# A change to a kernel

A Trainium2 kernel in Tile. Each change is traced through the code before it is run; then its result is given, and at the end why.

## The inputs

From the reference program:

~~~python
kernel_name = 'mk_adaln_d2_jaxref_r8_7e34f6'
~~~

The reference program's inputs, by name, type and shape:

~~~text
L0_attn_x: float32 [8, 256, 128]
L0_attn_W_qkv: float32 [128, 384]
L0_attn_b_qkv: float32 [384]
L0_attn_W_out: float32 [128, 128]
L0_attn_b_out: float32 [128]
L0_ffn_Wfc_s: float32 [128, 512]
L0_ffn_bfc_s: float32 [512]
L0_ffn_Wproj_s: float32 [512, 128]
L0_ffn_bproj_s: float32 [128]
L0_ffn_Wr: float32 [128, 8]
L0_ffn_Wfc: float32 [8, 128, 512]
L0_ffn_bfc: float32 [8, 512]
L0_ffn_Wproj: float32 [8, 512, 128]
L0_ffn_bproj: float32 [8, 128]
L0_c: float32 [8, 128]
L0_wmod: float32 [128, 768]
L1_attn_w_q: float32 [16, 64, 128]
L1_attn_w_k: float32 [16, 64, 128]
L1_attn_w_v: float32 [16, 64, 128]
L1_attn_w_o: float32 [128, 1024]
L1_ffn_gate_w: float32 [128, 16]
L1_ffn_gate_b: float32 [16]
L1_ffn_shared_wg: float32 [128, 64]
L1_ffn_shared_wu: float32 [128, 64]
L1_ffn_shared_wd: float32 [64, 128]
L1_ffn_experts_wg: float32 [16, 128, 64]
L1_ffn_experts_wu: float32 [16, 128, 64]
L1_ffn_experts_wd: float32 [16, 64, 128]
L1_c: float32 [8, 128]
L1_wmod: float32 [128, 768]
~~~

## The kernel

This version passes the check below. Parts that the changes do not touch are left out, as marked.

~~~python
import math
from contextlib import ExitStack
import concourse.bass as bass
import concourse.tile as tile
from concourse import mybir
from concourse.masks import make_causal_mask, make_identity
from concourse._compat import with_exitstack
F32 = mybir.dt.float32
BF16 = mybir.dt.bfloat16
I32 = mybir.dt.int32
AF = mybir.ActivationFunctionType
ALU = mybir.AluOpType
AX = mybir.AxisListType
P = 128
B, S = 8, 256
NT = B * S
TW = 512
# ... lines 18 to 25 left out
MASKED = -1e30
# ... lines 27 to 30 left out
WF, WB, WPK = FC * P, 2 * FC * P, 2 * FC * P + FC
R_MIN, R_MAX = 1e-30, 1e20
@with_exitstack
def general_path(ctx: ExitStack, tc: tile.TileContext, i: dict, out: bass.AP):
    nc = tc.nc
    const = ctx.enter_context(tc.tile_pool(name="const", bufs=1))
# ... lines 37 to 39 left out
    small = ctx.enter_context(tc.tile_pool(name="small", bufs=4))
# ... lines 41 to 69 left out
    w0p = l0.enter_context(tc.tile_pool(name="w0", bufs=1))
# ... lines 71 to 73 left out
    wout = load(w0p, "wout", nc.gpsimd)
    bout = load(w0p, "bout", nc.gpsimd)
    ident = const.tile([P, P], F32, name="ident")
# ... lines 77 to 81 left out
    eps = const.tile([P, 1], F32, name="eps")
# ... lines 83 to 106 left out
    def modulation(n):
        sc = small.tile([P, B], F32, tag="sc", name=f"sc{n}")
# ... lines 109 to 112 left out
        md = const.tile([P, 6, B], F32, tag=f"md{n}", name=f"md{n}")
# ... lines 114 to 126 left out
    md = [modulation(n) for n in range(2)]
    def layernorm(w, m, ks, kc, tag):
# ... lines 129 to 143 left out
        nt_ps = ps_b([P, TW], f"nt{tag}")
# ... lines 145 to 152 left out
    def batch_cols(tiles, b):
        return tiles[b * S // TW][:, bass.ds(b * S % TW, S)]
    def attention(pool, dh, project, scores, finish, layer):
        state = {}
        def stage_scores(b, g, part):
# ... lines 158 to 163 left out
            sc = ps_a([P, nh, nk], f"sc{tag}")
# ... lines 165 to 175 left out
        def stage_transpose(b, g, part):
# ... lines 177 to 181 left out
            pt = pool.tile([P, 4, P], F32, tag="pt", bufs=3, name=f"pt{tag}")
            evacuate(pt, tp)
            state["pt", b, g, part] = pt
        def stage_values(b, g, part):
            pt = state.pop(("pt", b, g, part))
# ... lines 187 to 274 left out
    with tc.tile_pool(name="at0", bufs=2) as ap0:
# ... lines 276 to 304 left out
        def finish0(b, osb):
            tp = ps_b([P, 2, P], f"ot0_{b}")
            for j in range(2):
                nc.tensor.transpose(tp[:, j, :], osb[:, j].rearrange("p n d -> p (n d)"), ident)
            aT = ap0.tile([P, S], F32, tag="aT", name=f"aT0_{b}")
            nc.vector.tensor_scalar(aT, tp.rearrange("p j t -> p (j t)"), bqkv[:, 2:3], None, ALU.add)
            y = ps_d([P, S], f"y0_{b}")
            nc.tensor.matmul(out=y, lhsT=wout, rhs=aT, start=True, stop=True)
            t = ap0.tile([P, S], F32, tag="t", name=f"t0_{b}")
            nc.vector.tensor_scalar(t, y, bout, md[0][:, 2, b : b + 1], ALU.add, ALU.mult)
            xb = batch_cols(x, b)
            nc.vector.tensor_tensor(xb, xb, t, ALU.add)
# ... lines 317 to 321 left out
    with tc.tile_pool(name="ff0", bufs=2) as fp0, tc.tile_pool(name="rt0", bufs=1) as rp0:
# ... lines 323 to 374 left out
    with tc.tile_pool(name="at1", bufs=2) as ap1:
# ... lines 376 to 406 left out
        def scores1(sc, b, head, part):
            nk = sc.shape[2]
            for k in range(sc.shape[1] // 2):
                c = head // 2 + k
                pair = sc[:, 2 * k : 2 * k + 2, :]
# ... lines 412 to 416 left out
        def finish1(b, osb):
            aT = ap1.tile([P, NC1, S], F32, tag="aT", name=f"aT1_{b}")
            for c in range(0, NC1, 2):
                tp = ps_b([P, 2, S], f"ot1_{b}_{c}")
                for k in range(2):
                    for j in range(2):
                        src = osb[:, j, 2 * (c + k) : 2 * (c + k) + 2, :].rearrange("p n d -> p (n d)")
                        nc.tensor.transpose(tp[:, k, bass.ts(j, P)], src, ident)
# ... lines 425 to 428 left out
            xb = batch_cols(x, b)
            nc.vector.scalar_tensor_tensor(xb, y, md[1][:, 2, b : b + 1], xb, ALU.mult, ALU.add)
        attention(ap1, D1, project1, scores1, finish1, 1)
    for w in range(NW):
        layernorm(w, md[1], 3, 4, f"1b{w}")
    with tc.tile_pool(name="ff1", bufs=3) as fp1, tc.tile_pool(name="rt1", bufs=1) as rp1:
        lg = router_logits(w1["gate_w"], E1, "1")
        pr = rp1.tile([P, NTT, E1], F32, name="pr1")
        nc.vector.tensor_tensor(pr, lg, gate_b.unsqueeze(1).to_broadcast([P, NTT, E1]), ALU.add)
        nc.scalar.activation(pr, pr, AF.Sigmoid)
        gates1 = top2_weights(rp1, pr, E1, "1")
        NP = E1 // 2
# ... lines 441 to 455 left out
        def ffn1_project(w, p, a):
# ... lines 457 to 460 left out
            if p == NP:
                t = fp1.tile([P, TW], F32, tag="t", name=f"tf1_{w}")
                nc.vector.tensor_tensor(t, h[w], outs[w], ALU.add)
                for j in range(TW // S):
                    b = w * (TW // S) + j
                    xb = batch_cols(x, b)
                    nc.vector.scalar_tensor_tensor(
                        xb, t[:, bass.ts(j, S)], md[1][:, 5, b : b + 1], xb, ALU.mult, ALU.add
                    )
                ot = ps_b([P, TW // P, P], f"ot_{w}")
                for j in range(TW // P):
                    nc.tensor.transpose(ot[:, j, :], x[w][:, bass.ts(j, P)], ident)
# ... lines 473 to 482 left out
def fast_path(ctx: ExitStack, tc: tile.TileContext, i: dict, out: bass.AP, bad: bass.AP):
    nc = tc.nc
    const = ctx.enter_context(tc.tile_pool(name="const", bufs=1))
# ... lines 486 to 488 left out
    small = ctx.enter_context(tc.tile_pool(name="small", bufs=4))
# ... lines 490 to 493 left out
    w0p = l0.enter_context(tc.tile_pool(name="w0", bufs=1))
    ap0 = l0.enter_context(tc.tile_pool(name="at0", bufs=2))
    pp_scope = ExitStack()
    pp = pp_scope.enter_context(tc.tile_pool(name="ps0", bufs=2, space=bass.MemoryType.PSUM))
# ... lines 498 to 503 left out
    TT = TW // P
# ... lines 505 to 508 left out
    cT = [load(const, "c0", nc.sync)]
# ... lines 510 to 512 left out
    cT.append(load(const, "c1", nc.sync))
# ... lines 514 to 516 left out
    wout = load(w0p, "wout", nc.sync)
    load_x(1)
    wmod.append(load(w0p, "wmod1", nc.sync))
# ... lines 520 to 523 left out
    ident = const.tile([P, P], F32, name="ident")
    make_identity(nc, ident)
    eps = const.tile([P, 1], F32, name="eps")
    nc.vector.memset(eps, EPS)
    minus_half = const.tile([P, 1], F32, name="minus_half")
    nc.vector.memset(minus_half, -0.5)
    nc.vector.memset(good, 1.0)
    allb = const.tile([P, P], BF16, name="allb")
    nc.vector.memset(allb, 1.0)
    hm = const.tile([P, H], F32, name="hm")
    nc.gpsimd.memset(hm, 1.0)
    for base, cm, step in ((0, 1, -D0), (D0 - 1, -1, D0)):
        nc.gpsimd.affine_select(
            out=hm, in_=hm, compare_op=ALU.is_ge, fill=0.0, base=base,
            pattern=[[step, H]], channel_multiplier=cm,
        )
    vm = [ap0.tile([P, 2, H // 2, 64], F32, tag=f"vm{n}", bufs=1, name=f"vm{n}") for n in range(3)]
    def clear_vm(n):
        nc.gpsimd.memset(vm[n], 0.0)
# ... lines 543 to 553 stand in the diff
        nc.gpsimd.iota(ints[:, 64:], pattern=[[0, 1]], base=0, channel_multiplier=1)
        nc.gpsimd.tensor_copy(nums, ints)
        nc.gpsimd.tensor_scalar(rank, num[:, :E1], -1.0, float(E1), ALU.mult, ALU.add)
        nc.gpsimd.memset(before, 1.0)
# ... lines 558 to 563 stand in the diff
            channel_multiplier=0,
        )
    load_x(2)
    load_x(3)
    wr = load(w0p, "wr", nc.sync)
    w1 = {n: load(w1p, n, nc.sync) for n in ("wq1", "wk1", "wv1")}
    wsh = load(w0p, "wsh", nc.sync)
    bp32 = w0p.tile([P, TT, P], F32, name="bp32")
    wds1 = w1p.tile([P, P], F32, name="wds1")
    gate_b = w1p.tile([P, E1], F32, name="gate_b")
    GB, GA, SB, CB, BG, SA, CA = range(7)
    md = [const.tile([P, 7, B], F32, tag=f"md{n}", name=f"md{n}") for n in range(2)]
    silu_c = []
# ... lines 577 to 582 stand in the diff
            nc.tensor.matmul(
                out=mp[:, what, :], lhsT=wmod[n][:, bass.ts(k, P)], rhs=silu_c[n], start=True, stop=True
            )
        m = md[n]
        nc.vector.tensor_copy(m[:, SA:, :], mp[:, SA:, :])
# ... lines 588 to 593 stand in the diff
            neg = small.tile([P, B], F32, tag="neg", name=f"neg{n}{k}")
            sign = small.tile([P, B], F32, tag="sign", name=f"sign{n}{k}")
            g = m[:, k, :]
            nc.vector.tensor_scalar(neg, g, -1.0, None, ALU.mult)
            nc.vector.tensor_scalar(sign, g, 0.0, 2.0, ALU.is_ge, ALU.mult)
# ... lines 599 to 604 stand in the diff
        nc.tensor.transpose(rp, m.rearrange("p k b -> p (k b)"), ident)
        rows = small.tile([7 * B, P], F32, tag="mrows", bufs=2, name=f"mrows{n}")
        nc.vector.tensor_copy(rows, rp)
        rd = dram.tile([7, B, P], F32, name=f"mrd{n}")
        nc.sync.dma_start(out=rd.rearrange("k b p -> (k b) p"), in_=rows)
        return rd
    def spread(t, rd, first, n):
# ... lines 612 to 616 left out
    def layernorm_steps(w, m, ks, kc, tag, ps_, tokens=None):
        measure, normalise, modulate = layernorm_parts(w, m, ks, kc, tag, ps_, tokens)
        def both():
            measure()
            normalise()
        return [both, modulate]
    def layernorm_parts(w, m, ks, kc, tag, ps_, tokens=None, tiles=range(TT)):
# ... lines 624 to 626 left out
        def measure():
            st = small.tile([P, nt, 6], F32, tag="st", name=f"st{tag}")
            mv = small.tile([P, nt, 2], F32, tag="mv", name=f"mv{tag}")
            for k, j in enumerate(tiles):
# ... lines 631 to 633 left out
            rstd = small.tile([P, nt, 1], F32, tag="rstd", name=f"rstd{tag}")
            if by_power:
                nc.vector.tensor_scalar(rstd, mv[:, :, 1:2], EPS, None, ALU.add)
                nc.gpsimd.tensor_tensor(rstd, rstd, minus_half.unsqueeze(1).to_broadcast([P, nt, 1]), ALU.pow)
            kept.extend((mv, rstd))
        def normalise():
            rstd, mv = kept.pop(), kept.pop()
            if not by_power:
                nc.scalar.activation(rstd, mv[:, :, 1:2], AF.Sqrt, bias=eps)
                nc.vector.reciprocal(rstd, rstd)
            xn = lnp.tile([P, nt, P], F32, tag="xn", name=f"xn{tag}")
            for k, j in enumerate(tiles):
                nc.vector.tensor_scalar(
                    xn[:, k, :], x[w][:, j, :], mv[:, k, 0:1], rstd[:, k, :], ALU.subtract, ALU.mult
                )
            kept.append(xn)
        def modulate():
            xn = kept[0]
            nt_ps = ps_([P, nt * P], f"nt{tag}")
            for k in range(nt):
# ... lines 654 to 659 stand in the diff
                )
            if tokens:
                tokens(w, xn)
        return [measure, normalise, modulate]
    def of_batches(rows, w):
        return rows[:, bass.ts(w, 2), :].unsqueeze(2).to_broadcast([P, 2, 2, P])
# ... lines 666 to 670 left out
    def batch_cols(tiles, b):
        return tiles[b * S // TW][:, bass.ds(b * S % TW, S)]
# ... lines 673 to 678 left out
    def causal(pt):
        nc.gpsimd.affine_select(
            out=pt, in_=pt, compare_op=ALU.is_ge, fill=0.0, base=0,
            pattern=[[0, pt.shape[1]], [1, P]], channel_multiplier=-1,
        )
# ... lines 684 to 690 left out
    def top2(*args):
        for step in top2_steps(*args):
            pass
    def top2_steps(pool, p, s12, best, tag, out_of_it=-4.0):
        shape = list(p.shape)
        ne = shape[2]
        rk = rank[:, E1 - ne :].unsqueeze(1).to_broadcast(shape)
# ... lines 698 to 700 left out
        for k in range(2):
            src = p if k == 0 else work
            nc.vector.tensor_reduce(best[:, :, k : k + 1], src, AX.X, ALU.max)
            nc.vector.tensor_tensor(eq, src, best[:, :, k : k + 1].to_broadcast(shape), ALU.is_equal)
            nc.vector.tensor_tensor(eq, eq, rk, ALU.mult)
            nc.vector.tensor_reduce(top, eq, AX.X, ALU.max)
            nc.vector.tensor_tensor(s12[:, :, k, :], rk, top.to_broadcast(shape), ALU.is_equal)
            if k == 0:
                nc.vector.scalar_tensor_tensor(work, s12[:, :, 0, :], out_of_it, p, ALU.mult, ALU.add)
                yield
    class Sorted:
        def __init__(self, pool, tag, ne, nt, nd):
# ... lines 713 to 720 left out
            self.yidx = pool.tile([P, nt, 2], I32, name=f"yidx{tag}")
            self.rowi = pool.tile([P, nd], I32, name=f"rowi{tag}")
            self.widx = pool.tile([P, nd], I32, name=f"widx{tag}")
# ... lines 724 to 732 left out
        def clear(self, zero):
            m = zero.shape[1]
            self.fill = nc.sync.dma_start(
                out=self.xs.rearrange("(p a) c -> p (a c)", p=P).rearrange("p (n m) -> p n m", m=m),
                in_=zero.unsqueeze(1).to_broadcast([P, self.ne * self.cap // m, m]),
            ).ins
            self.scatters = []
        def place(self, *args):
            for _ in self.place_steps(*args):
                pass
        def place_steps(self, first, nt, tokens, ps_):
# ... lines 744 to 755 left out
            yield
            rk = ps_(shape, f"rk{self.tag}_{n}")
            nc.tensor.matmul(out=rk, lhsT=before, rhs=m, start=True, stop=False)
            for k in range(1, nt):
                nc.tensor.matmul(out=rk, lhsT=allb, rhs=mz[:, 3 - k : 3 - k + nt, :], start=False, stop=False)
            nc.tensor.matmul(out=rk, lhsT=allb, rhs=seen.unsqueeze(1).to_broadcast(shape), start=False, stop=True)
            at = self.tmp(shape, "at")
            nc.vector.tensor_tensor(at, rk, self.region.unsqueeze(1).to_broadcast(shape), ALU.add)
            pick = self.tmp([P, nt, 2, ne], "pick")
            nc.vector.tensor_tensor(pick, s, at.unsqueeze(2).to_broadcast([P, nt, 2, ne]), ALU.mult)
            slot = self.slot[:, bass.ds(first, nt)]
            nc.vector.tensor_reduce(slot, pick, AX.X, ALU.add)
            idx = self.tmp([P, nt, 2], "idx", I32)
            nc.vector.tensor_copy(idx, slot)
            for j in range(nt):
                for k in range(2):
                    yield
                    self.apart(nc.gpsimd.indirect_dma_start(
                        out=self.xs[:, :], out_offset=bass.IndirectOffsetOnAxis(ap=idx[:, j, k : k + 1], axis=0),
                        in_=tokens()[:, j, :], in_offset=None,
                    ).ins)
        def apart(self, ins):
            group = f"scatters{self.tag}"
            if len(self.scatters) + 1 < 2 * self.nt:
                if self.scatters:
                    tc.declare_no_dep(ins, group=group, reason="different rows")
                    tc.add_manual_dep(ins, self.fill.name, WAIT, reason="rows are cleared first")
# ... lines 783 to 786 left out
            self.scatters.append(ins)
        def tables(self, *args):
            for _ in self.tables_steps(*args):
                pass
        def tables_steps(self, ps_, rows):
# ... lines 792 to 800 left out
            nc.vector.tensor_tensor(
                more, cnt.unsqueeze(2).to_broadcast([P, ne, nm]), steps.unsqueeze(1).to_broadcast([P, ne, nm]),
# ... lines 803 to 808 left out
            nc.vector.tensor_tensor(
                t8, lower[:, :ne, :ne], nmore.rearrange("p e o -> p o e").to_broadcast([P, ne, ne]), ALU.mult
# ... lines 811 to 814 left out
            nc.vector.scalar_tensor_tensor(
                begin, first_r, float(-P), self.region.unsqueeze(1), ALU.mult, ALU.add
# ... lines 817 to 819 left out
            nc.vector.tensor_tensor(
                on_, tiles.unsqueeze(2).to_broadcast([P, nd, ne]), first_r.to_broadcast([P, nd, ne]), ALU.is_ge
# ... lines 822 to 824 left out
            nc.vector.tensor_tensor(on_, on_, begin.to_broadcast([P, nd, ne]), ALU.mult)
# ... lines 826 to 833 left out
            if rows:
# ... lines 835 to 839 left out
            yield
# ... lines 841 to 845 left out
            nc.vector.tensor_tensor(
                picks, s12, self.region.unsqueeze(1).unsqueeze(1).to_broadcast(shape), ALU.mult
            )
            nc.vector.tensor_reduce(q, picks, AX.X, ALU.add)
            yield
            jump = once([P, 1, ne], "jump")
            nc.vector.tensor_scalar(jump, self.region.unsqueeze(1), -float(P) / cap, None, ALU.mult)
            nc.vector.scalar_tensor_tensor(jump, first_r, float(P), jump, ALU.mult, ALU.add)
            nc.vector.tensor_scalar(jump, jump, float((ne - 1) * P), None, ALU.add)
            nc.vector.tensor_tensor(picks, s12, jump.unsqueeze(1).to_broadcast(shape), ALU.mult)
            jumps = once([P, nt, 2], "jumps")
            nc.vector.tensor_reduce(jumps, picks, AX.X, ALU.add)
            yield
# ... lines 859 to 886 left out
    measure, normalise, modulate = layernorm_parts(0, md[0], SA, CA, "0a0", ps_ln)
    measure()
    modulation(0)
    jm = ap0.tile([P, 4], F32, bufs=1, name="jm")
    nc.vector.tensor_reduce(jm, hm.rearrange("p (g j) -> p j g", j=4), AX.X, ALU.add)
    nc.vector.tensor_scalar(jm, jm, 1.0 / math.sqrt(D0), None, ALU.mult)
    normalise()
# ... lines 894 to 900 stand in the diff
        hb = batch_cols(h, b)
        qk = ps_ln([P, 2, S], f"qk0_{b}")
        for k in range(2):
            nc.tensor.matmul(out=qk[:, k, :], lhsT=wqkv[:, bass.ts(k, P)], rhs=hb, start=True, stop=True)
        qm = ap0.tile([P, 4, S], F32, tag="qm", name=f"qm0_{b}")
        k = ap0.tile([P, S], F32, tag="k", name=f"k0_{b}")
        nc.scalar.activation(k, qk[:, 1, :], AF.Identity, bias=bqkv[:, 1:2])
        for j in range(4):
            nc.scalar.activation(
                qm[:, j, :], qk[:, 0, :], AF.Identity, bias=jb[:, j : j + 1], scale=jm[:, j : j + 1]
            )
        st0["qk", b] = qm, k
    def project_v0(b):
        hb = batch_cols(h, b)
# ... lines 915 to 919 left out
        nc.vector.tensor_tensor(
            vm[b % 3].rearrange("p k a (m c) -> p k (a m) c", m=2)[:, :, :, 0:D0],
            vp.rearrange("p k (h d) -> p k h d", d=D0),
            bv.rearrange("p (h d) -> p h d", d=D0).unsqueeze(1).to_broadcast([P, 2, H, D0]), ALU.add,
        )
    def scores0(b, u, between):
        qm, k = st0["qk", b]
        pt = ap0.tile([P, 4, 512], F32, tag="pt", bufs=4, name=f"pt0_{b}_{u}")
        cols = bass.ts(u // 2, P)
        for half in range(2):
            sc = pp.tile([P, 2, 512], F32, tag="s", name=f"sc0_{b}_{u}_{half}")
            for n in range(2):
                r = bass.ts(2 * half + n, 32)
# ... lines 933 to 946 stand in the diff
        st0["pt", b, u] = pt
    def values0(b, u):
        v = vm[b % 3]
        pt = st0.pop(("pt", b, u))
        if u == 0:
            st0["o", b] = pp.tile([P, 2, S], F32, tag="o", name=f"o0_{b}")
        o = st0["o", b]
        for n in range(2 if u < 2 else 4):
            j = 2 * u + n if u < 2 else n
            for g in range(4):
                q = bass.ds(0, S) if u < 2 else bass.ds(P, P)
                nc.tensor.matmul(
                    out=o[bass.ts(g, 32), j // 2, q], lhsT=v[:, u // 2, 2 * g + j // 2, bass.ds(24 * (j % 2), 32)],
                    rhs=pt[:, g, bass.ts(n, S if u < 2 else P)],
                    start=(u == 0 and n == 0), stop=(u == 2 and n == 3), skip_group_check=True,
                )
    def normalise0(b):
        o = st0.pop(("o", b))
        ot = ap0.tile([P, 2, S // 32, 32], F32, tag="ot", bufs=1, name=f"ot0_{b}")
        nc.vector.transpose(ot.rearrange("p s k c -> p (s k c)"), o.rearrange("p s q -> p (s q)"))
        r = rs0[:, b]
        nc.vector.reciprocal(r, ot[:, :, :, 16:18])
        at = ap0.tile([P, S // 32, 2, 2, D0], F32, tag="t", name=f"at0_{b}")
        for s in range(2):
            nc.vector.tensor_tensor(
                at[:, :, s], ot[:, s, :, 0:16].rearrange("p k (m d) -> p k m d", m=2),
                r[:, s].unsqueeze(3).to_broadcast([P, S // 32, 2, D0]), ALU.mult,
            )
        aT = ap0.tile([P, S], F32, tag="aT", name=f"aT0_{b}")
        nc.vector.transpose(aT, at.rearrange("p k s m d -> p (k s m d)"))
        st0["aT", b] = aT
    def add_bias(w):
        nc.vector.tensor_tensor(by_batch(x[w]), by_batch(x[w]), of_batches(mdb0[:, BG - 1], w), ALU.add)
    def finish0(b):
        aT = st0.pop(("aT", b))
        xb = batch_tokens(b)
        shape = [P, 2, P]
        y = ps_ln(shape, f"y0_{b}")
        for j in range(2):
            nc.tensor.matmul(
                out=y[:, j, :], lhsT=aT[:, bass.ts(j, P)], rhs=mdb0[:, GA - 1, b, :], start=True, stop=True
            )
# ... lines 989 to 995 stand in the diff
    def norm0(bs):
        kept = []
        name = f"0b{bs[0]}"
        def tokens():
            ht = tokens0[bs] = ap0.tile([P, 2 * bs[1], P], F32, tag="ht", bufs=2, name=f"ht{name}")
            nc.gpsimd.tensor_tensor(by_batch(ht), by_batch(kept[0]), rows_of_span(mdb0[:, CB - 1], bs), ALU.mult)
            nc.gpsimd.tensor_tensor(by_batch(ht), by_batch(ht), rows_of_span(mdb0[:, SB - 1], bs), ALU.add)
        first = 2 * (bs[0] % 2)
        return [
            *layernorm_parts(
                bs[0] // 2, md[0], SB, CB, name, ps_ln, lambda w, xn: kept.append(xn),
                range(first, first + 2 * bs[1]),
            ),
            tokens,
        ]
    def route0(bs):
        nt = 2 * bs[1]
        first = 2 * bs[0]
        ts = bass.ds(first, nt)
        name = f"0_{bs[0]}"
        shape = [P, nt, E0]
        lg = ps_ln(shape, f"lg{name}")
        for j in range(nt):
            c = bass.ts((first + j) % TT, P)
            nc.tensor.matmul(out=lg[:, j, :], lhsT=h[bs[0] // 2][:, c], rhs=wr, start=True, stop=True)
        s = z0.s12[:, ts]
        yield from top2_steps(ap0, lg, s, g12[:, ts], name, -1e30)
        yield from z0.place_steps(first, nt, lambda: tokens0[bs], ps_ln)
    def gates0(first, nt):
        ts = bass.ds(first, nt)
        g = g12[:, ts]
        name = f"g0_{first}"
        th = ap0.tile([P, nt, 1], F32, tag="red", name=f"th{name}")
        nc.vector.tensor_tensor(th, g[:, :, 0:1], g[:, :, 1:2], ALU.subtract)
        nc.scalar.activation(th, th, AF.Tanh, scale=0.5)
        yield
        nc.vector.tensor_scalar(g[:, :, 0:1], th, 0.5, 0.5, ALU.mult, ALU.add)
        nc.vector.tensor_scalar(g[:, :, 1:2], th, -0.5, 0.5, ALU.mult, ALU.add)
        pick = ap0.tile([P, nt, 2, E0], F32, tag="pickg", bufs=1, name=f"pick{name}")
        nc.vector.tensor_tensor(pick, z0.s12[:, ts], g.unsqueeze(3).to_broadcast([P, nt, 2, E0]), ALU.mult)
        nc.vector.tensor_tensor(gates[:, ts, 0:E0], pick[:, :, 0, :], pick[:, :, 1, :], ALU.add)
    hid0 = {}
    def shared_hidden0(w):
        for _ in shared_hidden_steps0(w):
            pass
    def shared_hidden_steps0(w):
        hs = hid0[w] = ap0.tile([P, FC, TW], F32, tag="pt", bufs=4, name=f"hs0_{w}")
        for half in range(FC // 2):
            hp = pp.tile([P, 2, TW], F32, tag="s", name=f"hp0_{w}_{half}")
            for k in range(2):
                c = 2 * half + k
                nc.tensor.matmul(out=hp[:, k, :], lhsT=wsh[:, bass.ts(c, P)], rhs=h[w], start=True, stop=True)
            for k in range(2):
                c = 2 * half + k
                nc.scalar.activation(
                    hs[:, c, :], hp[:, k, :], AF.Gelu_apprx_tanh, bias=wsh[:, WB + c : WB + c + 1]
                )
            yield
    def turn_gates0(w):
        gp = ps_ln([P, P], f"gp0_{w}")
        nc.tensor.transpose(gp, gates[:, bass.ts(w, TT), :].rearrange("p j e -> p (j e)"), ident)
        gT = hid0["g", w] = ap0.tile([P, P], F32, tag="gT", bufs=2, name=f"gT0_{w}")
        nc.vector.tensor_copy(gT, gp)
    def shared_project0(w):
        for _ in shared_project_steps0(w):
            pass
    def shared_project_steps0(w):
        hs, gT = hid0.pop(w), hid0.pop(("g", w))
        y = hid0["y", w] = pp.tile([P, TT, P], F32, tag="o", name=f"ysh_{w}")
        for j in range(TT):
# ... lines 1066 to 1071 left out
            yield
    def shared_add0(w):
        t = ap0.tile([P, TT, P], F32, tag="hst", bufs=3, name=f"sh_{w}")
        nc.vector.tensor_tensor(by_batch(t), by_batch(hid0.pop(("y", w))), of_batches(gb0, w), ALU.mult)
        if w == 2:
            yield
# ... lines 1078 to 1081 left out
    def fetch_weights0(n):
        tag, bufs = places[n % 5]
        wt = tl["w", n] = ap0.tile([P, WPK], F32, tag=tag, bufs=bufs, name=f"wt_{n}")
# ... lines 1085 to 1088 left out
    def fetch_rows0(n):
        xg = tl["x", n] = ap0.tile([P, P], F32, tag="xg", bufs=6, name=f"xg_{n}")
# ... lines 1091 to 1096 left out
    def turn0(n):
        xT_ps = ps_ln([P, P], f"xT_{n}")
        nc.tensor.transpose(xT_ps, tl.pop(("x", n)), ident)
        xT = tl["xT", n] = ap0.tile([P, P], F32, tag="xT", bufs=2, name=f"xTs_{n}")
        nc.vector.tensor_copy(xT, xT_ps)
    def hidden0(n):
        xT, wt = tl.pop(("xT", n)), tl["w", n]
        hp = pp.tile([P, FC, P], F32, tag="s", name=f"hp_{n}")
        hs = tl["hs", n] = ap0.tile([P, FC, P], F32, tag="hst", bufs=3, name=f"hst_{n}")
        for c in range(FC):
            nc.tensor.matmul(out=hp[:, c, :], lhsT=wt[:, bass.ts(c, P)], rhs=xT, start=True, stop=True)
        for c in range(FC):
            nc.scalar.activation(hs[:, c, :], hp[:, c, :], AF.Gelu_apprx_tanh, bias=wt[:, WB + c : WB + c + 1])
    def tile_project0(n):
# ... lines 1111 to 1116 left out
        tag, bufs = (("aT", 2), ("k", 2))[n % 2]
        ysb = ap0.tile([P, P], F32, tag=tag, bufs=bufs, name=f"ysb_{n}")
# ... lines 1119 to 1124 left out
    def combine0(pool, b):
# ... lines 1126 to 1131 left out
        nc.vector.tensor_tensor(t, t, gb0[:, b : b + 1, :].to_broadcast([P, 2, P]), ALU.mult)
        xb = batch_tokens(b)
        nc.vector.tensor_tensor(xb, xb, t, ALU.add)
    early, ends, behind = {}, {}, {}
    def at(n, *steps):
        early.setdefault(n, []).extend(steps)
    def at_end(n, *steps):
        ends.setdefault(n, []).extend(steps)
    def at_head(n, head, step):
        behind.setdefault(n, {}).setdefault(head, []).append(step)
    def one(steps):
        return lambda: next(steps, None)
    def apart_on_gpsimd():
        nc.gpsimd.memset(most, P - 0.5)
    def scatter(go, times):
        for _ in range(times):
            apart_on_gpsimd()
# ... lines 1149 to 1188 stand in the diff
    clear_vm(1)
    other_constants()
    zero = ap0.tile([P, 512], F32, tag="hst", bufs=3, name="zero")
    nc.gpsimd.memset(zero, 0.0)
    clear_vm(2)
    z0 = Sorted(xp, "0", E0, NTT, (2 * NT - 2) // P)
    z1 = Sorted(xp, "1", E1, 3 * TT, ND1)
    gates = ap0.tile([P, NTT, 32], F32, bufs=1, name="gates")
    rs0 = ap0.tile([P, B, 2, S // 32, 2], F32, bufs=1, name="rs0")
    wst = []
    def set_up():
        rd0 = rows_of(0, md[0])
        spread(mdb0, rd0, GA, 4)
        spread(gb0.unsqueeze(1), rd0, GB, 1)
# ... lines 1203 to 1209 left out
        for e in range(E0 - 3):
            wst.append(ap0.tile([P, WPK], F32, bufs=1, name=f"wst{e}"))
# ... lines 1212 to 1214 left out
    rd1 = []
    for n in range(N0):
# ... lines 1217 to 1220 left out
        if u == 1 and b + 1 < B:
            project0(b + 1)
            project_v0(b + 1)
        for step in early.pop(n, ()):
            step()
        if n > 1:
# ... lines 1227 to 1242 stand in the diff
        fetch_weights0(n)
    hides[0]()
    finish0(B - 1)
    norm7[0]()
    go6()
    turn_gates0(0)
    hides[0]()
    norm7[1]()
    go6()
# ... lines 1252 to 1262 stand in the diff
    go7()
    scatter(go6, 4)
    hides[1]()
    go7()
    scatter(go7, 4)
    turn_gates0(1)
    hides[1]()
    one(shared_add0(0))()
    for n in range(6):
        fetch_rows0(n)
    tables = one(z0.tables_steps(ps_ln, True))
    for _ in range(4):
# ... lines 1275 to 1283 left out
    one(shared_add0(1))()
    for _ in range(4):
        projects[2]()
    turn0(0)
    last_add = one(shared_add0(2))
# ... lines 1289 to 1305 left out
    for j in range(2):
        gather0(ap0, 0, j)
    shared_hidden0(3)
    shared_project0(3)
    combine0(ap0, 0)
    for step in layernorm_parts(0, md[1], SA, CA, "1a0", ps_ln, tiles=range(2)):
        step()
    one(shared_add0(3))()
# ... lines 1314 to 1316 left out
    lp = l1.enter_context(tc.tile_pool(name="l1", bufs=2))
    dp1 = l1.enter_context(tc.tile_pool(name="rd1", bufs=2, space=bass.MemoryType.DRAM))
    pp = l1.enter_context(tc.tile_pool(name="ps1", bufs=2, space=bass.MemoryType.PSUM))
# ... lines 1320 to 1325 left out
    on = lp.tile([P, 4, 32], F32, bufs=1, name="on")
# ... lines 1327 to 1332 left out
    def project_qk1(b, u):
        hb = batch_cols(h, b)
# ... lines 1335 to 1342 left out
    def project_v1(b, u):
        hb = batch_cols(h, b)
        half, j = divmod(u, 2)
        if j == 0:
            st1["v", b, half] = lp.tile([P, 2, 512], F32, tag="v", bufs=3, name=f"v1_{b}_{half}")
        vp = ps_ln([P, 512], f"vp1_{b}_{u}")
        nc.tensor.matmul(
            out=vp, lhsT=hb[:, bass.ts(j, P)], rhs=w1["wv1"][:, bass.ts(half, 512)], start=True, stop=True
        )
        nc.scalar.copy(st1["v", b, half][:, j, :], vp)
    blocks = ((0, slice(0, S), slice(0, S)), (1, slice(S, 384), slice(P, S)))
    def scores1(b, u, between):
        q, k = st1.pop(("q", b, u)), st1.pop(("k", b, u))
        for m in range(2):
            c = 2 * u + m
            sc = pp.tile([P, 2, 512], F32, tag="s", name=f"sc1_{b}_{c}")
            pt = lp.tile([P, 2, 384], F32, tag="pt", bufs=4, name=f"pt1_{b}_{c}")
            for kb, cols, qs in blocks:
                for n in range(2):
                    r = bass.ts(n, D1)
                    nc.tensor.matmul(
                        out=sc[:, n, cols], lhsT=k[r, m, bass.ts(kb, P)], rhs=q[r, m, qs], start=True, stop=True
                    )
            nc.scalar.activation(pt, sc[:, :, 0:384], AF.Exp, scale=1.0 / math.sqrt(D1))
            for n in range(2):
                w = pt[:, n, :].rearrange("p (a q) -> p a q", q=P)
                causal(w[:, 0:3:2, :])
                for step in between.get(2 * m + n, ()):
                    step()
            st1["pt", b, c] = pt
    def values1(b, u):
        v = st1["v", b, u // 2]
        if u == 0:
            st1["s", b] = pp.tile([P, S], F32, tag="sum", bufs=1, name=f"sum1_{b}")
# ... lines 1377 to 1379 left out
        pts = [st1.pop(("pt", b, 2 * u + m)) for m in range(2)]
# ... lines 1381 to 1440 left out
    def norm1(bs):
        kept = []
        name = f"{bs[0]}_{bs[1]}"
        def tokens():
            ht = tokens1[bs] = lp.tile([P, 2 * bs[1], P], F32, tag="ht", name=f"ht1_{name}")
# ... lines 1446 to 1469 left out
        nc.scalar.activation(p, p, AF.Exp, scale=-1.0)
# ... lines 1471 to 1513 left out
    def weights1(m, t):
        rows = bass.ts(t % 2, I1)
# ... lines 1516 to 1541 left out
    def project_tiles(m):
        a = sq.pop(("a", m))
        y = [pp.tile([P, 2, P], F32, tag=tag, bufs=1, name=f"yq1_{m}_{tag}") for tag in ("o", "sum")]
# ... lines 1545 to 1557 left out
    NP = E1 // 2
# ... lines 1559 to 1562 left out
    def gate_rows(k):
        gT_ps = pp.tile([E1, 2, P], F32, tag="s", name=f"gT1_{k}")
        for j in range(2):
            nc.tensor.transpose(gT_ps[:, j, :], gates1[:, 2 * k + j, :], ident)
# ... lines 1567 to 1571 left out
        for half in range(2):
            if k == 0:
                gp1[half] = lp.tile([P, NP // 2, 2, S], F32, tag="ou", name=f"gp_{half}")
            for n in range(2):
                nc.sync.dma_start(
                    out=gp1[half][bass.ts(n, I1), :, k, :],
                    in_=gate_d[bass.ts(half, NP // 2), n, k, :].partition_broadcast(I1),
# ... lines 1579 to 1584 left out
    def dense_hidden(p):
        gu = pp.tile([P, 2, TW], F32, tag="s", name=f"gud1_{p}")
        for k, what in enumerate(("wg1", "wu1")):
# ... lines 1588 to 1599 left out
    def shared_hidden(w):
        gu = pp.tile([P, 2, TW], F32, tag="s", name=f"gus1_{w}")
        for k, what in enumerate(("wg1", "wu1")):
# ... lines 1603 to 1608 left out
    def shared_project(w):
        a = hid.pop(("s", w))
        for n in range(2):
            tag = {0: "o", 1: "sum", 2: "p", 3: "p"}[w + n]
# ... lines 1613 to 1625 left out
    def gather1(j):
        k, n = divmod(j, 3)
        if n == 0:
            sums["yg", k] = lp.tile([P, 3, 2, P], F32, tag="pt", bufs=4, name=f"yg1_{k}")
        z1.gather(sums["yg", k][:, n], j)
    def combine1(j):
        w, n = divmod(j, TT)
        if n == 0:
            sums[w] = lp.tile([P, TT, P], F32, tag="ht", name=f"tc1_{w}")
        t = sums[w]
        yg, g = sums["yg", j // 3][:, j % 3], g12_1[:, j, :]
        nc.scalar.activation(t[:, n, :], yg[:, 0, :], AF.Copy, scale=g[:, 0:1])
# ... lines 1638 to 1642 left out
    def flag():
        whole = small.tile([P, 1], F32, tag="whole", bufs=1, name="whole")
        nc.vector.tensor_reduce(whole, good, AX.X, ALU.min)
        yield
# ... lines 1647 to 1650 left out
    def first_norm(w):
        return layernorm_parts(w, md[1], SA, CA, f"1a{w}", ps_ln)
    spread(mdb1, rd1[0], GB, 4)
# ... lines 1654 to 1662 left out
    measure, normalise, modulate = layernorm_parts(0, md[1], SA, CA, "1a1", ps_ln, tiles=range(2, TT))
    at_end(0, lambda: combine(1), measure)
    at(1, normalise)
    at_end(1, modulate)
    for j in range(2):
        at_head(0, 1 + 2 * j, lambda j=j: gather(2, j))
        at_head(1, 1 + 2 * j, lambda j=j: gather(3, j))
    at_end(1, lambda: combine(2))
    at_end(2, lambda: combine(3))
    for w in range(1, NW):
        n = 8 * w
        if w > 1:
            for k in range(4):
                at_head(n - 13 + k, 3, lambda w=w, k=k: gather(2 * w + k // 2, k % 2))
            at_end(n - 9, lambda w=w: combine(2 * w))
            at_end(n - 8, lambda w=w: combine(2 * w + 1))
        measure, normalise, modulate = first_norm(w)
        n -= 7 if w > 1 else 6
        at_end(n, measure)
        at(n + 1, normalise)
        at_end(n + 1, modulate)
    for b in range(B - 1):
        n = 4 * b + 6 if b < B - 2 else N - 1
        at(n, *[lambda b=b, u=u: normalise1(b, u) for u in range(4)])
        at_end(n, lambda b=b: finish1(b))
    for bs in ((0, 2), (2, 2), (4, 1), (5, 1)):
        n = 4 * sum(bs) + 2
        measure, normalise, modulate, tokens, add = norm1(bs)
        go = one(route1(bs))
        at_end(n, measure)
        at(n + 1, normalise)
# ... lines 1694 to 1703 stand in the diff
            at_end(n + 7, add)
    tables = one(z1.tables_steps(ps_ln, True))
    at_end(29, tables, lambda: fetch_weights1(4), lambda: fetch_weights1(5))
    at_end(30, *[lambda m=m: fetch_rows1(m) for m in range(4)], *[lambda m=m: find_rows1(m) for m in range(4, NQ)],
          lambda: fetch_weights1(6))
    for n in range(N):
# ... lines 1710 to 1719 left out
        for step in early.pop(n, ()):
# ... lines 1721 to 1730 left out
    go6, go7 = (one(route1((b, 1))) for b in (B - 2, B - 1))
# ... lines 1732 to 1746 left out
    for _ in range(3):
# ... lines 1748 to 1759 left out
    go6()
# ... lines 1761 to 1766 left out
    go6()
# ... lines 1768 to 1773 left out
    go6()
# ... lines 1775 to 1779 left out
    go6()
# ... lines 1781 to 1788 left out
    go7()
    go7()
    shared_project(0)
    shared_project(2)
    go7()
# ... lines 1794 to 1796 left out
    go7()
# ... lines 1798 to 1843 left out
def adaln_two_layers(tc: tile.TileContext, i: dict, out: bass.AP):
    nc = tc.nc
    with tc.tile_pool(name="flag", bufs=1) as fp:
# ... lines 1847 to 1924 left out
~~~

## The check

Each version is built for the chip and then run in the instruction-level simulator with its race detector on. The run must end, and the outputs must be finite and agree with the reference within bounds. A version can fail by a data race, a semaphore race, a deadlock, NaN or inf, wrong values, a read of memory that it has not written, or a refusal by the build. The simulator fills memory that was never written with NaN and refuses most reads of bytes that still belong to an earlier tile. Tile gives a tile its slot at its first write; tiles of one tag take their slots in the order in which the code first writes them, while other ready work may be reordered; a deadlock over slots is found when the kernel is built.

## Change 1, to the kernel above

~~~diff
--- before.py
+++ after.py
@@ -543,11 +543,12 @@
         for m in range(2):
             nc.gpsimd.memset(vm[n].rearrange("p k a c -> p (k a) c")[:, :, 16 + 25 * m : 17 + 25 * m], 1.0)
     clear_vm(0)
-    ints = const.tile([P, 65], I32, name="ints")
+    ints = ap0.tile([P, 65], I32, tag="hst", bufs=3, name="ints")
     nums = const.tile([P, 65], F32, name="nums")
     num, pnum = nums[:, :64], nums[:, 64:]
     rank = const.tile([P, E1], F32, name="rank")
     before = const.tile([P, P], BF16, name="before")
+    masked = const.tile([P, P], BF16, name="masked")
     lower = const.tile([P, E1, E1], F32, name="lower")
     def other_constants():
         nc.gpsimd.iota(ints[:, :64], pattern=[[1, 64]], base=0, channel_multiplier=0)
@@ -558,6 +559,7 @@
         nc.gpsimd.affine_select(
             out=before, in_=before, compare_op=ALU.is_ge, fill=0.0, base=-1, pattern=[[1, P]], channel_multiplier=-1
         )
+        nc.vector.tensor_scalar(masked, ident, MASKED, None, ALU.mult)
         nc.gpsimd.memset(lower, 1.0)
         nc.gpsimd.affine_select(
             out=lower, in_=lower, compare_op=ALU.is_ge, fill=0.0, base=-1, pattern=[[1, E1], [-1, E1]],
@@ -577,6 +579,7 @@
     for n in range(2):
         silu_c.append(small.tile([P, B], F32, tag="sc", name=f"sc{n}"))
         nc.scalar.activation(silu_c[n], cT[n], AF.Silu)
+    nc.scalar.activation(small.tile([P, 1], F32, tag="early", bufs=1, name="early"), eps, AF.Exp)
     def modulation(n):
         mp = ps_ln([P, 7, B], f"mp{n}")
         for k, what in enumerate((SA, CA, GA, SB, CB, GB)):
@@ -588,6 +591,9 @@
         nc.vector.tensor_scalar_add(m[:, CA, :], m[:, CA, :], 1.0)
         nc.vector.tensor_copy(m[:, 0:BG, :], mp[:, 0:BG, :])
     def finish_modulation(n):
+        for _ in finish_modulation_steps(n):
+            pass
+    def finish_modulation_steps(n):
         m = md[n]
         nc.vector.tensor_scalar_add(m[:, CB, :], m[:, CB, :], 1.0)
         for k in (GA, GB):
@@ -599,6 +605,7 @@
             nc.vector.tensor_tensor(neg, neg, g, ALU.max)
             nc.vector.tensor_scalar(neg, neg, 0.25, None, ALU.max)
             nc.vector.scalar_tensor_tensor(g, sign, -1.0, neg, ALU.add, ALU.mult)
+            yield
         nc.vector.tensor_scalar(m[:, BG, :], m[:, GA, :], bout, None, ALU.mult)
     def rows_of(n, m):
         rp = ps_ln([7 * B, P], f"mr{n}")
@@ -654,6 +661,12 @@
                 nc.tensor.transpose(nt_ps[:, bass.ts(k, P)], xn[:, k, :], ident)
             for k in range(nt * P // S):
                 b = w * (TW // S) + tiles[0] * P // S + k
+                if tag.startswith("0a") and w:
+                    nc.scalar.activation(
+                        batch_cols(h, b), nt_ps[:, bass.ts(k, S)], AF.Identity,
+                        bias=m[:, ks, b : b + 1], scale=m[:, kc, b : b + 1],
+                    )
+                    continue
                 nc.vector.tensor_scalar(
                     batch_cols(h, b), nt_ps[:, bass.ts(k, S)], m[:, kc, b : b + 1], m[:, ks, b : b + 1],
                     ALU.mult, ALU.add,
@@ -894,7 +907,7 @@
     modulate()
     jb = ap0.tile([P, 4], F32, bufs=1, name="jb")
     nc.vector.tensor_scalar(jb, jm, bqkv[:, 0:1], None, ALU.mult)
-    SPANS0 = ((0, 2), (2, 2), (4, 2), (6, 1), (7, 1))
+    SPANS0 = ((0, 2), (2, 2), (4, 1), (5, 1), (6, 1), (7, 1))
     most = xp.tile([P, 1], F32, name="most")
     st0 = {}
     def project0(b):
@@ -933,14 +946,15 @@
                 rhs = qm[r, bass.ts(u, 2), :] if u < 2 else qm[r, :, P:]
                 nc.tensor.matmul(
                     out=sc[:, n, :].rearrange("p (a q) -> p a q", q=rhs.shape[2]), lhsT=k[r, cols], rhs=rhs,
-                    start=True, stop=True,
+                    start=True, stop=u < 2,
+                )
+            for n in range(2 if u == 2 else 0):
+                nc.tensor.matmul(
+                    out=sc[:, n, :].rearrange("p (a q) -> p a q", q=P), lhsT=before,
+                    rhs=masked.unsqueeze(1).to_broadcast([P, 4, P]), start=False, stop=True,
                 )
             nc.scalar.activation(pt[:, bass.ts(half, 2), :], sc, AF.Exp)
-            if (b, u) == (B - 1, 2):
-                causal(pt[:, bass.ts(half, 2), :].rearrange("p g (a q) -> p (g a) q", q=P))
-            elif half == 1 and u == 2:
-                causal(pt.rearrange("p g (a q) -> p (g a) q", q=P))
-            elif half == 1:
+            if half == 1 and u < 2:
                 causal(pt.rearrange("p g (a q) -> p (g a) q", q=S)[:, :, 0:P])
             for step in between.get(half, ()):
                 step()
@@ -989,7 +1003,7 @@
         nc.vector.tensor_tensor(xb, xb, y, ALU.add)
     def scale_wout():
         rows = mdb0[:, GA - 1]
-        nc.gpsimd.tensor_tensor(rows, rows, wout.unsqueeze(1).to_broadcast([P, B, P]), ALU.mult)
+        nc.vector.tensor_tensor(rows, rows, wout.unsqueeze(1).to_broadcast([P, B, P]), ALU.mult)
     def rows_of_span(rows, bs):
         return rows[:, bass.ds(*bs), :].unsqueeze(2).to_broadcast([P, bs[1], 2, P])
     tokens0 = {}
@@ -1149,40 +1163,49 @@
             go()
     N0 = 3 * B
     at_end(3, lambda: modulation(1))
-    at_end(4, lambda: finish_modulation(1), lambda: add_bias(0), lambda: scale_wout())
-    at_end(7, lambda: rd1.append(rows_of(1, md[1])))
+    at_end(4, lambda: normalise0(0))
+    at_end(5, lambda: scale_wout(), lambda: add_bias(0), lambda: add_bias(1))
+    ending = one(finish_modulation_steps(1))
+    at_end(7, ending)
+    at_end(9, ending)
+    at_end(10, ending)
+    at_end(13, lambda: rd1.append(rows_of(1, md[1])))
     for w in range(1, NW):
         measure, normalise, modulate = layernorm_parts(w, md[0], SA, CA, f"0a{w}", ps_ln)
         n = 6 * w - 6
         at_end(n, measure)
         at(n + 1, normalise)
+        if w > 1:
+            at_end(n + 1, lambda w=w: add_bias(w))
         at_end(n + 3, modulate)
-        at_end(n + 8, lambda w=w: add_bias(w))
-    for b in range(B - 1):
+    at(6, lambda: finish0(0))
+    for b in range(1, B - 1):
         at_end(3 * b + 4, lambda b=b: normalise0(b))
-        if b < B - 2:
-            at(3 * b + 6, lambda b=b: finish0(b))
-        else:
-            at_end(3 * b + 5, lambda b=b: finish0(b))
+        at_end(3 * b + 5, lambda b=b: finish0(b))
     ways = {}
-    for bs in SPANS0[:3]:
-        n = 3 * sum(bs) + 3
+    spots = {
+        0: ((13, 1), (14, 0), (14, 0), (14, 1), (16, 1), (17, 0), (17, 0), (17, 1)),
+        2: ((19, 1), (20, 0), (20, 0), (20, 1), (22, 1), (23, 0), (23, 0), (23, 1)),
+        4: ((23, 1),), 5: (),
+    }
+    for bs in SPANS0[:4]:
+        n = 3 * sum(bs) + 2
         measure, normalise, modulate, tokens = norm0(bs)
         go = ways[bs] = one(route0(bs))
-        at(n, measure)
-        at_end(n, normalise)
-        at(n + 1, modulate, tokens)
-        at_end(n + 1, go)
-        at(n + 2, go)
-        if bs[0] < 4:
-            at(n + 3, go)
-            for k, unit in enumerate((4, 4, 5, 5, 6, 7, 8, 8)):
-                at_head(n + unit, k % 2, go if k % 2 else lambda go=go: scatter(go, 1))
-        else:
-            at_end(n + 2, go)
+        at_end(n, measure)
+        at(n + 1, normalise)
+        at(n + 2, modulate, tokens)
+        at_end(n + 2, go)
+        at(n + 3, go)
+        if bs[0] < 5:
+            at(n + 4, go)
+        for unit, head in spots[bs[0]]:
+            at_head(unit, head, lambda go=go: scatter(go, 1))
     first_gates, last_gates = one(gates0(0, 8)), one(gates0(8, 8))
-    at_end(20, first_gates)
-    at(22, first_gates)
+    at_end(19, first_gates)
+    at(21, first_gates)
+    norm6, norm7 = norm0(SPANS0[4]), norm0(SPANS0[5])
+    at_end(23, norm6[0])
     project0(0)
     project_v0(0)
     finish_modulation(0)
@@ -1227,16 +1250,15 @@
             values0(*divmod(n - 2, 3))
         for step in ends.pop(n, ()):
             step()
-    go4 = ways[SPANS0[2]]
-    norm6, norm7 = norm0(SPANS0[3]), norm0(SPANS0[4])
-    go6, go7 = one(route0(SPANS0[3])), one(route0(SPANS0[4]))
+    go4, go5 = ways[SPANS0[2]], ways[SPANS0[3]]
+    go6, go7 = one(route0(SPANS0[4])), one(route0(SPANS0[5]))
     hides = [one(shared_hidden_steps0(w)) for w in range(3)]
     projects = [one(shared_project_steps0(w)) for w in range(3)]
-    norm6[0]()
+    norm6[1]()
     values0(B - 1, 1)
+    go5()
+    scatter(go4, 2)
     values0(B - 1, 2)
-    norm6[1]()
-    scatter(go4, 3)
     normalise0(B - 1)
     norm6[2]()
     for n in range(len(wst), E0):
@@ -1252,11 +1274,12 @@
     projects[0]()
     norm7[2]()
     norm6[3]()
-    scatter(go4, 2)
+    scatter(go4, 1)
+    scatter(go5, 2)
     projects[0]()
     go7()
     go6()
-    scatter(go4, 3)
+    scatter(go5, 2)
     norm7[3]()
     projects[0]()
     projects[0]()
@@ -1694,10 +1717,13 @@
         at_end(n + 1, modulate, tokens)
         at(n + 2, go)
         at_end(n + 2, go, go, go, go)
-        at_end(n + 3, go)
+        if bs[0] < 5:
+            at(n + 4, go)
+        else:
+            at_end(n + 3, go)
         for k in range(4 * bs[1]):
             if bs[0] < 5:
-                at_head(n + 4 + k // 2, 1 + 2 * (k % 2), go)
+                at_head(n + 5 + k // 2, 1 + 2 * (k % 2), go)
             else:
                 at_head(n + 4, k, go)
         if bs[0] < 5:
~~~

### Trace

1. The hunks in order.
- `ints` moves to `ap0` tag "hst". New const `masked` [P,P] bf16 is written in `other_constants`.
- An Exp goes into a one-off tile `early`.
- `finish_modulation` now runs through a generator, `finish_modulation_steps`.
- `modulate` uses ScalarE for tags "0a" with w>0.
- SPANS0 splits (4,2) into (4,1) and (5,1).
- In `scores0`, u==2 is masked by an extra matmul and `causal` is dropped there.
- `scale_wout` moves to VectorE.
- The layer 0 schedule and its tail change.
- Layer 1 moves one `go` and its scatters later.

2. `ints`. The first writes of "hst" run in code order: the two iotas in `other_constants()`, then `zero`, then the later [P,512] tiles. With three slots, `ints` takes one. `gpsimd.tensor_copy(nums, ints)` is the only printed read and follows in the same function. 65 int32 is 260 bytes in a 2048-byte slot. Const loses 260 bytes, while `masked` adds 256 and `early` at least 4, so space is about level.

3. `masked`. The writer is `tensor_scalar(masked, ident, MASKED, None, ALU.mult)` on VectorE. `ident` comes from `make_identity` earlier, and `other_constants()` is called before the loop holding every `scores0`. MASKED is -1e30, within bf16 range, and zeros become -0. Tile tracks the read.

4. Is the mask oriented correctly? `before` keeps base -1 + q - p >= 0, so before[p,q]=1 for q>p. The product out[i,j] = sum_p before[p,i]*masked[p,j] = -1e30 where i>j. Here i is the key and j the query. The removed `causal` filled 0 where q - p < 0, meaning key > query: the same set. For u==2, `cols` is keys 128-255 and the queries are `P:`, the diagonal block, repeated 4 times, so [P,4,P] fits 512 columns. Exp of about -1e30 gives 0. The values match.

5. Is the accumulation legal? `sc[:, n, :]` is 512 fp32, one 2 KiB bank per n. The score matmul has start=True and writes all 128 partitions. The mask matmul has start=False, stop=True over the same region. The Trainium skill's PSUM page says a `first_mm` matmul clears only its own bank and a later one without it adds where bits are set. The score for n=1 clears bank 1, not bank 0.

The row question: the score uses a 32-row group and the mask uses all 128 rows. The skill's stated hazard is different row tiles reaching one bank together. The mask occupies the score's own row group, and the TensorE page says MATMULs start and complete in program order. bf16 operands into fp32 PSUM are already used by `rk`. Some residual doubt stays on the mixed row sizes, with no fault shown.

6. For u==2 no `causal` call remains for `pt`; `values0` reads `pt` after the Exp, a tracked dependency. For u<2, `half == 1` keeps its call.

7. `modulate` on ScalarE: Identity with scale=m[:,kc] and bias=m[:,ks] equals mult then add. The operands are [P,1] fp32, with a PSUM source and an SBUF destination. `continue` skips only the vector form.

8. Generator `finish_modulation_steps(1)`: the call at end 7 does CB and GA, end 9 does GB, end 10 does BG; `rows_of(1)` is at end 13. `modulation(1)` is at end 3. Nothing is skipped. `finish_modulation(0)` drains the whole generator.

9. Bias and residual. x[1]: measure at end 0, normalise at 1, `add_bias(1)` at end 5. x[2]: measure at end 6, normalise at 7, bias at end 7. x[3]: 12, 13, 13. Each bias lands after the attention norm has read x and before its `finish0` (b=2 at end 11, b=4 at end 17, b=6 at end 23). `scale_wout` at end 5 precedes `finish0(0)` at 6. Its VectorE inputs both start at partition 0.

10. Span timing: n=8, 14, 17, 20. `finish0(1)`, (3), (4), (5) are appended to ends 8, 14, 17, 20 before the matching `measure`, so x is complete. `finish0(6)` at end 23 precedes `norm6[0]`. `h` for batch 5 is rewritten at 22, after `project0(5)` read it at n=13.

11. Route counts: one call to the top-2 yield, one to the place yield, one to the first scatter yield, then 2*nt scatters.
- (0,2): calls at end 10, 11, 12, then 8 spots from 13 to 17.
- (2,2): 16, 17, 18, then 8 spots from 19 to 23.
- (4,1): end 19, 20, 21, then 1 spot plus 2 plus 1, making 4.
- (5,1): end 22, 23, `go5()`, then 2 plus 2, making 4.

With 6 and 7 the total is 8+8+4+4+4+4=32, which is 2*NTT, so `apart` still sees its last scatter last. Place calls stay in span order for `seen`.

12. Slots of "ht", bufs=2. ht0 is written at 10, ht2 at 16, ht4 at 19 (ht0's last scatter is at 17), ht5 at 22. Can ht5 get a slot? In code order ht2 still has scatters at (22,1) and 23, and ht4 has all four to come. ht5's first write must wait for ht2's release. Do those ht2 scatters depend on ht5? They need ht2, the `idx` from 18, the fill, and the declared no-dep group; `memset(most)` does not read ht5. The write is not ready, while the scatters are ready work that may be scheduled ahead. No cycle is visible. ht6, written by `norm6[3]()` before `scatter(go4, 1)`, has the same shape and closes the same way.

13. `idx` tags: two spans are live at once (2 with 4, 4 with 5, 5 with 6). The old code also had two, go4 with go6. The `tmp` depth is in lines left out. `xn` overlaps in code order at 9 (0b0 normalised before the 0a2 modulate), but 0a2's transposes need nothing from 0b0, so no cycle forms there.

14. `first_gates` at end 19 needs g12 for tiles 0-7, and (2,2) finishes its top-2 at 17. That closes.

15. Layer 1: the moved `go` at n+4 precedes the scatters at n+5. (4,1) uses 26, then 27 and 28; (5,1) is unchanged: its `go` at end 29 stands before `tables` appended to the same end, and its scatters follow at 30. "ht" for (5,1) is written at end 27, after (2,2)'s scatters at 23-26.

16. No fault follows from the printed lines. The riskiest new access is ht5's slot at step 12, closed by ht2's scatters not depending on it; next is the mask accumulation, closed by same-bank program order with start=False. A pass is forecast, with a slot deadlock as the leading alternative.

Verdict before the run: it passes the check (chance of passing: 80 in 100).

### Result

The version deadlocked.

~~~text
DeadlockException: Deadlock detected!
Tile ht0b5_1327 (needed by I-1328, InstTensorTensor from kernel.py::1015) is waiting for a slot of tag 'ht' of pool 'at0' (bufs=2); all of that tag's slots are held by ht0b2_1011, ht0b4_1174.
If the tiles on a line above must be live at the same time, raise bufs= for their tag or give some of them another tag.
  line 1947, in kernel: with tile.TileContext(nc) as tc:
~~~

## Trying a fix

I-1328, a tensor_tensor of tokens(), needs ht0b5_1327; ht0b2_1011 and ht0b4_1174 hold both "ht" slots. The new span (5,1) has n=20, so `at(n + 2, modulate, tokens)` writes it at 22. The (2,2) spots keep three scatters for unit 23, and (4,1) scatters first at (23,1). Step 12 counted on those later scatters running ahead; the build did not let them free a slot. The old spans needed no such overtaking: each release came first in code. The same slip follows: `norm6[3]()` writes ht6 while ht5 and the last ht4 scatter are outstanding. A repair must put releases before first writes. Moving tokens for span 5 to end 23 and ht4's last scatter before `norm6[3]()` needs no third 2048-byte slot.

~~~diff
--- before.py
+++ after.py
@@ -1195,5 +1195,9 @@
         at_end(n, measure)
         at(n + 1, normalise)
-        at(n + 2, modulate, tokens)
+        at(n + 2, modulate)
+        if bs[0] < 5:
+            at(n + 2, tokens)
+        else:
+            at_end(n + 3, tokens)
         at_end(n + 2, go)
         at(n + 3, go)
@@ -1274,6 +1278,6 @@
     projects[0]()
     norm7[2]()
+    scatter(go4, 1)
     norm6[3]()
-    scatter(go4, 1)
     scatter(go5, 2)
     projects[0]()
~~~

At end 23 all eight ht2 scatters are in the code before ht5; ht4's fourth precedes ht6, and ht5's fourth precedes ht7. Two slots then suffice. Scatter counts stay 32, and tokens still precede go5's first scatter. The xn of 0b5 lives until end 23, before `norm6[1]()` writes the next one. No space is added. A hidden slot or space fault, likely in left-out lines, or a fault of the mask matmul remains possible. Chance of passing: 80 in 100.

The patched version passed the check.

The passing run confirms that two slots suffice once ht5's first write comes later and ht4's last scatter comes earlier: a cure by order, keeping the split spans and all 32 scatters. It was not run on a chip. It gives up the early `tokens` of span 5, now at end 23, and lets `scatter(go4, 1)` go before `norm6[3]()`. No run tested that swap alone, so a deadlock at ht6 without it remains unproven. No further place needs mending in the printed lines. The try says that a repair must put releases before first writes; the message also offers more `bufs` or another tag, so that order is one repair and not the only one.

## Why change 1 failed

The message names the tile that waits, ht0b5, and the two that hold both slots, ht0b2 and ht0b4: a slot is free for a new tile only once the earlier tile's readers have been ordered, and readers that stand later in the code were not brought ahead of the waiting write. Which dependency or order kept them behind is not named. Likely it is a fixed order on Pool: the `tokens` writes, the `memset(most)` calls and the scatters all issue through `nc.gpsimd`.

Before the change, one older "ht" tile at most was still unfinished at a first write: the tile of (4,2) came at 22 with only span 2 open, span 0 having ended at 17.

On a chip. The build stops while the instructions are being ordered, so no program exists and nothing reaches a chip.

On a chip. The build stops while the instructions are being ordered, so no program exists and nothing reaches a chip.

The trace in hindsight. Step 12 reached the place and saw that both slots still had readers to come. Its list was likely one too long: the head step `(22, 1)` runs in `scores0`, whose call likely stands in left-out lines ahead of `early.pop(n, ())`.

It then closed with "the scatters are ready work that may be scheduled ahead". That they may be was taken as given. Showing that `memset(most)` and the scatters do not read ht5 rules out a direct data dependency on it, but does not show that they pass a blocked write issued through the same `nc.gpsimd`.

The same step closed ht6 "the same way". In code order `norm6[3]()` stood before `scatter(go4, 1)` while ht5 also had scatters left, so it was a second overfull place. No run shows that one failing by itself, and the patched version does not have it. Step 16 named a slot deadlock as the leading alternative, so the place was found and the verdict on it was wrong.

To carry over. When a change splits spans or moves delayed readers, count at each first write of a tag the earlier tiles whose last access comes later in the code; if that count reaches `bufs`, do not close it on the scheduler being free to move those readers ahead until it is shown that no dependency or order keeps them behind the waiting write.
